# A change to a kernel

A Trainium2 kernel in raw Bass. Each change is traced through the code before it is run; then its result is given, and at the end why.

## The inputs

From the reference program:

~~~python
kernel_name = 'mk_xattn_seq_d2_seqx_r4_7a4cc7'
~~~

The reference program's inputs, by name, type and shape:

~~~text
x: float32 [2, 1024, 256]
ctx_768: float32 [2, 77, 192]
L0_xattn_wq1: float32 [256, 1024]
L0_xattn_wk1: float32 [256, 1024]
L0_xattn_wv1: float32 [256, 1024]
L0_xattn_wo1: float32 [1024, 256]
L0_xattn_bo1: float32 [256]
L0_xattn_wq2: float32 [256, 1024]
L0_xattn_wk2: float32 [192, 1024]
L0_xattn_wv2: float32 [192, 1024]
L0_xattn_wo2: float32 [1024, 256]
L0_xattn_bo2: float32 [256]
L0_xattn_w_ff1: float32 [256, 2048]
L0_xattn_b_ff1: float32 [2048]
L0_xattn_w_ff2: float32 [1024, 256]
L0_xattn_b_ff2: float32 [256]
L0_xattn_g1: float32 [256]
L0_xattn_b1: float32 [256]
L0_xattn_g2: float32 [256]
L0_xattn_b2: float32 [256]
L0_xattn_g3: float32 [256]
L0_xattn_b3: float32 [256]
L1_xattn_ln1_g: float32 [256]
L1_xattn_ln1_b: float32 [256]
L1_xattn_ln2_g: float32 [256]
L1_xattn_ln2_b: float32 [256]
L1_xattn_ln3_g: float32 [256]
L1_xattn_ln3_b: float32 [256]
L1_xattn_sa_wq: float32 [256, 1024]
L1_xattn_sa_wk: float32 [256, 1024]
L1_xattn_sa_wv: float32 [256, 1024]
L1_xattn_sa_wo: float32 [1024, 256]
L1_xattn_sa_bo: float32 [256]
L1_xattn_ca_wq: float32 [256, 1024]
L1_xattn_ca_wk: float32 [192, 1024]
L1_xattn_ca_wv: float32 [192, 1024]
L1_xattn_ca_wo: float32 [1024, 256]
L1_xattn_ca_bo: float32 [256]
L1_xattn_ff_w1: float32 [256, 2048]
L1_xattn_ff_b1: float32 [2048]
L1_xattn_ff_w2: float32 [1024, 256]
L1_xattn_ff_b2: float32 [256]
~~~

## The kernel

This version passes the check below. Parts that the changes do not touch are left out, as marked.

~~~python
import collections
from contextlib import ExitStack
import numpy as np
import concourse.bass as bass
from concourse import mybir
from concourse.alu_op_type import AluOpType as ALU
F32 = mybir.dt.float32
F16 = mybir.dt.float16
ACT = mybir.ActivationFunctionType
AX = mybir.AxisListType
P = 128
BATCH, TOKENS, DIM = 2, 1024, 256
LAYERS = 2
ROUNDS = LAYERS * BATCH
HEADS, DH = 16, 64
INNER = HEADS * DH
CTX, CTX_DIM = 77, 192
FF = 4 * DIM
EPS = 1e-5
PAIRS = HEADS // 2
TILES = TOKENS // P
KC = DIM // P
BLK = 512
BLKS = TOKENS // BLK
W_SCALE = 64.0
W_BACK = 1.0 / W_SCALE
SM_SCALE = DH ** -0.5
Q_BACK = W_BACK * SM_SCALE
VW = 2 * DH + 1
OUT_W = DH + 1
HALF = TILES // 2
KEY_STEPS = TILES // 2
PIECE = 1024
FF_CHUNKS = FF // P
PIECES = 10
GROUPS = TILES // 2
X_HEADS = HEADS // 2
X_HALF = X_HEADS * CTX
X_TILES = 5
X_ROWS = 124
# ... lines 41 to 43 left out
X_RING, X_LAG = 4, 2
X_PARTS = [(i, h) for i in range(X_TILES) for h in range(X_HEADS)
# ... lines 46 to 49 left out
CTX_COLS = 186
def x_offset(i):
    return i * X_STRIDE % CTX
def x_parts(j):
    half, i = divmod(j, X_TILES)
# ... lines 55 to 71 left out
def x_merges(n):
    if n < 3:
        return []
    block, d = divmod(n - 3, X_STEPS)
    return [(block, p) for p in x_pairs(d)]
# ... lines 77 to 83 stand in the diff
def taken(steps):
    return [s for step in steps for s in (step, take(step))]
RING, LAG = 4, 3
SHIFT_STEPS = 4, 1
POLISHED = ((1, 2, 4, 5, 6), (1, 3, 4, 5, 7))
# ... lines 89 to 95 stand in the diff
    return [Step("k", b, par, 0, ahead) for b in range(BLKS)]
def values(par, ahead):
    return [Step("v", b, par, 0, ahead) for b in range(2)]
def maxima(par, head):
    first = [Step("arrive", 0, par, 0, 0)] if head == 0 else []
    tiles = [[Step("max", (t, h), par, head, 0) for h in range(BLKS)] for t in range(TILES)]
    tiles[0] = first + tiles[0]
    for half in range(2):
        last = (half + 1) * HALF - 1
        tiles[last] = tiles[last] + [Step("combine", half, par, head, 0)]
# ... lines 106 to 112 left out
def low(s, par, head, unit):
# ... lines 114 to 119 left out
def self_unit(pair, head):
    par, last, first = pair % 2, pair == PAIRS - 1, pair == 0
    nxt, behind = (((par, 1), (1 - par, 0)), ((1 - par, 0), (1 - par, 1)))[head]
    prv = (par, 0) if head == 1 else (1 - par, 1)
    before = head == 1 or not first
    after = (1 - head) if last else 2
# ... lines 126 to 133 left out
        for at, step in zip((0, 1, 2, 4), queries(1 - par, 1) + key_blocks(1 - par, 1)):
            placed[at].append(step)
    elif not last:
        for at, step in zip((1, 3), values(1 - par, 1)):
            placed[at].append(step)
    if head == 1 and not first:
        for at, h in ((4, 0), (6, 1)):
# ... lines 141 to 164 left out
    for s in range(TILES):
# ... lines 166 to 171 left out
        spread = [peaks[1:2], peaks[2:3], peaks[3:]] if len(peaks) > 2 else [[], peaks[1:], []]
# ... lines 173 to 194 left out
    for name, part in (("q0", q[:1]), ("k0", k[:1]), ("q1 k1", q[1:] + k[1:]), ("v0", v[:1])):
# ... lines 196 to 198 left out
        at = 1 + max(i for i, step in enumerate(tile) if step.kind == "max" and step.step[1] == 0)
# ... lines 200 to 203 left out
    par = (PAIRS - 1) % 2
# ... lines 205 to 210 left out
HIGHS = sum(ALL[k] for k in HIGH)
class Pace:
# ... lines 213 to 216 left out
    def walk(self, do, until=None):
        while self.next < len(STEPS):
            s = STEPS[self.next]
            self.next += 1
            if s.kind == "mark":
                if s.step == until:
                    return
                continue
            if s.kind == "unit":
                self.unit = s.par, s.head
                self.at, self.units = self.units // 2, self.units + 1
            do(s, self.at + s.ahead)
            self.passed[s.kind] += 1
    def here(self, *kinds):
        return sum(self.passed[k] for k in kinds)
    def n(self, *kinds, times=1):
        return (self.round * sum(ALL[k] for k in kinds) + self.here(*kinds)) * times
    def pairs(self, times=1):
# ... lines 235 to 243 left out
    def lows(self, step):
        unit = self.here("unit") - self.back(step)
        by_pool = self.polished(step)
        def mine(u, until=TILES):
# ... lines 248 to 251 left out
        return step.step in polished(self.here("unit") - self.back(step))
def build(nc, io):
    ctx = ExitStack()
    with ctx:
        def sb(name, shape, dtype=F32):
            return ctx.enter_context(nc.sbuf_tensor(name, shape, dtype))
        def ps(name, columns):
            return ctx.enter_context(nc.psum_tensor(name, [P, columns], F32))
        def sem(name):
            return ctx.enter_context(nc.semaphore(name))
# ... lines 262 to 280 left out
        ident16 = sb("ident16", [P, P], F16)
# ... lines 282 to 291 left out
        cT = [[sb(f"cT{b}{i}", [P, 2, CTX_COLS], F16) for i in range(2)] for b in range(BATCH)]
# ... lines 293 to 296 left out
        raw = [sb(f"raw_{e}", [P, PIECE]) for e in ("even", "odd")]
        wp = {kind: sb(f"wp{kind}", [P, 2, 6, P], F16) for kind in "SC"}
        m_at = 6 * PIECE
        wide = [sb(f"wide{i}", [P, m_at + M_WIDTH], F16) for i in range(2)]
        m_all = [w[:, m_at:m_at + M_WIDTH].rearrange("p (c n) -> p c n", c=KC) for w in wide]
        staged = [[sb(f"staged_{a}{i}", [P, TOKENS], F16) for i in range(2)] for a in "qk"]
        qa = [[sb(f"qa{p}{i}", [P, TOKENS], F16) for i in range(2)] for p in range(2)]
        qb = [[sb(f"qb{p}{i}", [P, TOKENS], F16) for i in range(2)] for p in range(2)]
        ka = [[sb(f"ka{p}{i}", [P, TOKENS], F16) for i in range(2)] for p in range(2)]
        kb = [[sb(f"kb{p}{i}", [P, TOKENS], F16) for i in range(2)] for p in range(2)]
        vals = [sb(f"vals{p}", [P, TILES, 2, VW], F16) for p in range(2)]
# ... lines 308 to 315 stand in the diff
        x_next = prob32[:, 2:4, :].rearrange("p s (t d) -> p (s t) d", d=DIM)
        gelu32 = prob32[:, :, 0:BLK]
        inner32 = prob32[:, :, BLK:2 * BLK]
        kd = [sb(f"kd{i}", [P, 2 * CTX], F16) for i in range(2)]
        xv = sb("xv", [P, 2 * len(X_PARTS), VW], F16)
# ... lines 321 to 337 stand in the diff
        params_loaded = sem("params_loaded")
        ctx_high = sem("ctx_high")
        ctx_split = sem("ctx_split")
        raw_loaded = [sem(f"raw_loaded_{e}") for e in ("even", "odd")]
        raw_used = [sem(f"raw_used_{e}") for e in ("even", "odd")]
        raw_scaled = [sem(f"raw_scaled_{e}") for e in ("even", "odd")]
# ... lines 344 to 380 left out
        CREDIT = 1
        held = sem("held")
        block = ctx.enter_context(nc.Block())
        def hold(eng, sem_, value):
            eng.wait_ge(sem_, value)
            eng.sem_inc(held, 1)
        @block.sync
        def _(sp):
            fetched = [0]
            def fetch(g, kind, n):
# ... lines 391 to 393 left out
                if kind == "W":
                    dest, source = raw[e][:, :], io["pieces"][l * PIECES + n, :, :]
                else:
                    dest, source = raw[e][:, 0:6 * P], io["pairs"][(2 * l + (kind == "C")) * PAIRS + n, :, :]
                if i >= 2:
                    sp.wait_ge(raw_used[e], i // 2)
                sp.dma_start(dest, source).then_inc(raw_loaded[e], 16)
            def store(g):
                sp.wait_ge(y_free, (g + 1) * (3 * TILES) + 2)
                sp.dma_start(io["out"][g % BATCH, :, :].rearrange("(t p) d -> p t d", p=P),
                             x[:, :, :]).then_inc(x_stored, 16)
            def load_next(g):
                source = io["x"] if g < BATCH else io["out"]
                sp.dma_start(x_next, source[g % BATCH, :, :].rearrange("(t p) d -> p t d", p=P))\
                  .then_inc(next_loaded, 16)
            def load_rows(l):
                sp.dma_start(rows[:, :, :], io["rows"][bass.ds(l, 1), :, :]
                             .to_broadcast([P, 3, DIM])).then_inc(rows_loaded, 16)
# ... lines 412 to 432 stand in the diff
                        if n < PAIRS:
                            fetch(g, kind, n)
                        elif g + 1 < ROUNDS:
                            fetch(g + 1, kind, n - PAIRS)
                    elif step.kind == "reload" and g:
                        sp.wait_ge(x_stored, g * 16 + CREDIT)
# ... lines 439 to 461 stand in the diff
                pace.walk(do)
            sp.sem_inc(x_stored, CREDIT)
            sp.sem_inc(a.head0_ready, CREDIT)
            sp.sem_inc(a.head1_ready, CREDIT)
            sp.sem_inc(a.row_ready, CREDIT)
            def load_first(p):
                sp.dma_start(x_next[:, 2 * p:2 * (p + 1), :],
                             io["x"][0, 2 * p * P:2 * (p + 1) * P, :].rearrange("(t p) d -> p t d", p=P))\
                  .then_inc(first_loaded[p], 16)
            load_first(0)
            load_first(1)
            fetch(0, "S", 0)
# ... lines 474 to 479 stand in the diff
            load_rows(0)
            fetch(0, "S", 1)
            fetch(0, "W", 0)
            for g in range(ROUNDS):
# ... lines 484 to 486 left out
                if g + 1 < ROUNDS:
                    hold(sp, y_full, g * (3 * TILES) + TILES + 1)
# ... lines 489 to 491 left out
                if g + 1 < ROUNDS:
                    fetch(g + 1, "S", 1)
                    fetch(g + 1, "W", 0)
                    if (g + 1) % BATCH == 0:
                        sp.wait_ge(bias_added, (g + 1) * 3 + CREDIT)
                        load_rows((g + 1) // BATCH)
            for p in range(GROUPS):
                sp.wait_ge(y_free, (ROUNDS * 3 - 1) * TILES + 2 * (p + 1) + 2)
# ... lines 500 to 502 left out
            sp.wait_ge(x_stored, (ROUNDS - 1 + GROUPS) * 16 + CREDIT)
        @block.gpsimd
        def _(pool):
            pool.memset(ident[:, :], 0.0).then_inc(consts_ready, 1)
            pool.memset(eps[:, :], EPS).then_inc(consts_ready, 1)
            pool.memset(minus_half[:, :], -0.5).then_inc(consts_ready, 1)
            pool.wait_ge(consts_ready, 3)
            pool.affine_select(out=ident[:, :], in_=ident[:, :], compare_op=ALU.not_equal, fill=1.0,
                               base=0, pattern=[[-1, P]], channel_multiplier=1).then_inc(consts_ready, 1)
            def constants():
                pool.memset(spread32, 1.0).then_inc(consts_ready, 1)
                pool.memset(mask_full, W_BACK).then_inc(consts_ready, 1)
                pool.wait_ge(consts_ready, 6)
                pool.affine_select(out=spread32, in_=spread32, compare_op=ALU.is_ge, fill=0.0,
                                   base=0, pattern=[[1, X_HALF]], channel_multiplier=-CTX).then_inc(consts_ready, 1)
                for n, (i, h) in enumerate(X_PARTS):
                    before = i * X_STRIDE - h * CTX
                    pool.affine_select(out=mask_full[:, n:n + 1], in_=mask_full[:, n:n + 1], compare_op=ALU.is_ge,
                                       fill=0.0, base=min(before, -1) if i else before, pattern=[[0, 1]],
                                       channel_multiplier=1).then_inc(consts_ready, 1)
                pool.wait_ge(consts_ready, 7 + len(X_PARTS))
                pool.tensor_copy(ident16[:, :], ident[:, :]).then_inc(consts_ready, 1)
                pool.affine_select(out=spread32, in_=spread32, compare_op=ALU.is_ge, fill=0.0,
                                   base=CTX - 1, pattern=[[-1, X_HALF]], channel_multiplier=CTX)\
                    .then_inc(consts_ready, 1)
                for n, (i, h) in enumerate(X_PARTS):
                    pool.affine_select(out=mask[:, n:n + 1], in_=mask_full[:, n:n + 1], compare_op=ALU.is_ge,
                                       fill=0.0, base=(h + 1) * CTX - 1 - i * X_STRIDE, pattern=[[0, 1]],
# ... lines 531 to 537 stand in the diff
                e = i % 2
                hold(pool, raw_loaded[e], (i // 2 + 1) * 16)
# ... lines 540 to 554 stand in the diff
            def split_piece(n):
                at = n % 8
                high, low = [w[:, at * PIECE:(at + 1) * PIECE] for w in wide]
                split(lambda e: raw[e][:, :], high, low, piece_split)
            def norm(index, p):
                two = slice(2 * p, 2 * p + 2)
                pool.wait_ge(moments_ready, index * TILES + 2 * (p + 1))
                pool.tensor_tensor(var_eps[:, two], mean_var[:, two, 1], eps[:, :], ALU.add)\
                    .then_inc(var_ready, 1)
                pool.wait_ge(var_ready, index * GROUPS + (p + 1))
                pool.tensor_tensor(rstd[:, two], var_eps[:, two], minus_half[:, :], ALU.pow)\
                    .then_inc(rstd_ready, 1)
# ... lines 567 to 575 left out
            def attention(g):
                pace = Pace(g)
                def do(step, pair):
# ... lines 579 to 591 left out
                    elif step.kind == "polish":
                        slot = pace.slot(step)
                        pool.wait_ge(a.exp_done, pace.tiles(step) + SCORE_RING)
                        pool.tensor_tensor(prob[1][:, slot, :], prob32[:, slot, :],
                                           prob[0][:, slot, :], ALU.subtract).then_inc(a.polished, 1)
                pace.walk(do)
            def cross(g):
                def polish(n):
                    slot = n % X_RING
                    pool.wait_ge(xexp_done, g * X_ALL + n + 1)
                    pool.tensor_tensor(prob[1][0:X_ROWS, slot, :], prob32[0:X_ROWS, slot, :],
                                       prob[0][0:X_ROWS, slot, :], ALU.subtract).then_inc(xpolished, 1)
                for n in range(X_ALL):
                    if x_by_pool(n):
                        polish(n)
                    if n == 1:
                        add_bias(g * 3 + 1, 1)
                    elif n == 3:
                        hold(pool, y_full, g * (3 * TILES) + TILES)
                        split_piece(8)
# ... lines 612 to 623 stand in the diff
                for p in range(GROUPS):
                    norm(g * 3 + 1, p)
                cross(g)
                for p in range(GROUPS):
                    norm(g * 3 + 2, p)
                add_bias(g * 3 + 2, 2)
                if g + 1 < ROUNDS:
                    for p in range(GROUPS):
                        norm(g * 3 + 3, p)
# ... lines 633 to 636 left out
        def _(pe):
            pe.sem_inc(a.scores_full, CREDIT)
# ... lines 639 to 643 left out
            def attention(g):
                pace = Pace(g)
                b = g % BATCH
                def bank():
                    n = pace.here(*HIGH)
                    if n >= len(first_high):
                        pe.wait_ge(a.work_free, pace.n(*HIGH) + HIGH_RING)
                    elif n >= 4:
                        pe.wait_ge(a.work_free, pace.n(*HIGH) - 3 + HIGH_RING)
# ... lines 653 to 655 left out
                def next_peak():
                    pe.wait_ge(a.peak_free, pace.n(*PEAK) + 1)
                    return self_peaks[pace.here(*PEAK) % PEAK_RING]
                def weight(kind, c, column):
                    return [wp[kind][:, part, column + (c if column == 0 else 2 * c), :] for part in range(2)]
                def do(step, pair):
# ... lines 662 to 695 left out
                    elif step.kind == "cv":
                        out = bank()
                        for k, i in enumerate(sorted({i for i, h in X_PARTS if h // 2 == pair % HALF})):
                            cols = slice(x_offset(i), x_offset(i) + X_ROWS)
                            for c in range(2):
                                last = three(out[0:X_ROWS, k * P:(k + 1) * P],
                                             [cT[b][part][:, c, cols] for part in range(2)],
                                             weight("C", c, 3), c == 0, c == 1)
                        last.then_inc(a.work_full, 1)
                    elif step.kind == "arrive":
                        pe.wait_ge(a.head0_ready, pace.n("arrive", times=8 * MOVES) + (8 * MOVES + CREDIT))
                    elif step.kind == "max":
                        if head == 1 and s == (0, 0):
# ... lines 709 to 722 stand in the diff
                        elif pace.here("score") == 1 and g:
                            pe.wait_ge(y_free, g * (3 * TILES) + 2)
                        pe.wait_ge(a.exp_done, pace.n("score") + 1)
                        out = scores[pace.here("score") % SCORE_RING]
                        q = slice(s // KEY_STEPS * BLK, (s // KEY_STEPS + 1) * BLK)
                        parts = [(slice(k * P, (k + 1) * P), slice(i * BLK, (i + 1) * BLK))
                                 for i in range(2) for k in (2 * (s % KEY_STEPS) + i,)]
                        for keys, at in parts:
                            pe.matmul(out[:, at], ka[par][head][:, keys], qa[par][head][:, q],
                                      start=True, stop=False)
                        if s % KEY_STEPS == 0:
                            pe.wait_ge(a.row_ready, pace.shifts(step) * 16 + CREDIT)
# ... lines 735 to 739 left out
                    elif step.kind == "value":
                        slot = pace.here("value") % RING
                        pe.wait_ge(a.polished if pace.polished(step) else a.refined, pace.lows(step))
                        first = s % KEY_STEPS == 0
# ... lines 744 to 790 left out
            def cross(g, walk):
# ... lines 792 to 815 left out
                def shift(block_):
# ... lines 817 to 825 left out
                def score(n, beside):
# ... lines 827 to 834 left out
                    for i in range(2):
                        half, tile = divmod(2 * d + i, X_TILES)
# ... lines 837 to 846 left out
                    for i in range(2):
                        half, tile = divmod(2 * d + i, X_TILES)
# ... lines 849 to 888 left out
                first, second = (g + 1) * HIGHS - 1 + HIGH_RING, (g + 1) * HIGHS + HIGH_RING
# ... lines 890 to 943 left out
            def feed_forward(g, ahead):
# ... lines 945 to 975 left out
                for t in range(TILES):
                    if t == 0:
                        pe.wait_ge(inner_ready, base + BLKS * FF_CHUNKS + 1)
                    if t % HALF == 0:
                        pe.wait_ge(inner_low, base + (t // HALF + 1) * FF_CHUNKS)
                    beside = {}
                    if ahead and t in (4, 5):
                        names = [f"max{2 * (t - 4) + i}{end}" for i in range(2) for end in (" first", "")]
                        beside = {c: (lambda name=name: ahead(name)) for c, name in zip((0, 2, 4, 6), names)}
                    project(index, t, 6, beside=beside)
                    if ahead:
                        for name in marks.get(t, []):
                            ahead(name)
            pe.wait_ge(consts_ready, 4)
# ... lines 990 to 998 stand in the diff
                cross(g, walk)
                walk = attention(g + 1) if g + 1 < ROUNDS else None
                feed_forward(g, walk)
        @block.scalar
        def _(act):
            act.sem_inc(a.exp_done, SCORE_RING)
            def attention(g):
# ... lines 1006 to 1009 left out
                def do(step, pair):
                    par, head, s = step.par, step.head, step.step
                    if step.kind == "start":
                        act.wait_ge(a.head0_ready, pace.pairs(8 * MOVES) + CREDIT)
                        act.wait_ge(a.head1_ready, pace.pairs(8 * MOVES) + CREDIT)
# ... lines 1015 to 1019 left out
                    elif step.kind == "v":
                        out = bank()
                        if s == 0 and pace.here("v") >= 4:
                            act.wait_ge(a.probs_used, pace.n("v", times=TILES) + (RING - 2 * TILES))
                        act.activation(vals[par][:, 4 * s:4 * (s + 1), :, DH:2 * DH],
                                       out[:, :].rearrange("p (t h d) -> p t h d", h=2, d=DH),
                                       ACT.Copy, scale=W_BACK).then_inc(a.work_high, 1)
# ... lines 1027 to 1030 left out
                    elif step.kind == "ck":
                        out = bank()
                        for h in range(2):
                            mine = slice(h * DH, (h + 1) * DH)
# ... lines 1035 to 1042 left out
                    elif step.kind == "cv":
                        out = bank()
                        mine = [(n, i, h) for n, (i, h) in enumerate(X_PARTS) if h // 2 == pair % HALF]
                        for n, i, h in mine:
                            at = (i - mine[0][1]) * P + h % 2 * DH
                            last = act.activation(xv[0:X_ROWS, pair // HALF * len(X_PARTS) + n, DH:2 * DH],
                                                  out[0:X_ROWS, at:at + DH], ACT.Identity,
                                                  scale=mask[0:X_ROWS, n:n + 1])
                        last.then_inc(a.work_high, 1)
                    elif step.kind == "score":
                        n = pace.here("score")
                        source = scores[n % SCORE_RING][:, :]
# ... lines 1055 to 1060 left out
            def norm(index, p, chunks=range(KC)):
                k, l = index % 3, index // (3 * BATCH)
                if 0 in chunks:
                    act.wait_ge(turned_full, index * GROUPS + (p + 1))
                    if index or p >= 2:
                        act.wait_ge(norm_split, index * GROUPS + (p - 1))
                for c in chunks:
                    source = turn_bank(index, p)[:, 2 * c * P:2 * (c + 1) * P]
                    gain = params[:, l, 2 * k * KC + c:2 * k * KC + c + 1]
                    bias = params[:, l, (2 * k + 1) * KC + c:(2 * k + 1) * KC + c + 1]
                    act.activation(hT[0][:, c, 2 * p * P:2 * (p + 1) * P], source, ACT.Identity,
                                   bias=bias, scale=gain)
                    last = act.activation(t32[:, p % 2, c, :], source, ACT.Identity,
                                          bias=bias, scale=gain)
                if KC - 1 in chunks:
                    last.then_inc(turned_out, 1)
            def cross(g):
# ... lines 1078 to 1083 left out
                def exponential(n):
                    act.wait_ge(xscores_full, g * X_ALL + n + 1)
                    if n >= X_RING:
                        heads, steps = x_used(n - X_RING)
# ... lines 1088 to 1091 left out
                    source = scores[n % 2][0:X_ROWS, :]
# ... lines 1093 to 1100 left out
            def feed_forward(g, ahead):
                index, l = g * 3 + 2, g // BATCH
                base = g * (BLKS * FF_CHUNKS)
                def high(n):
                    s, m = divmod(n, FF_CHUNKS)
                    act.wait_ge(inner_ready, base + (n + 3))
                    act.activation(oT[0][:, m, s * BLK:(s + 1) * BLK], inner32[:, n % 2, :], ACT.Copy,
                                   scale=W_BACK).then_inc(inner_high, 1)
                for n in range(BLKS * FF_CHUNKS):
# ... lines 1110 to 1119 left out
                    if ahead and 8 <= n < 12:
                        norm(index + 1, (n - 8) // 2, [n % 2])
                    elif ahead and n == 13:
                        ahead("q0")
                    elif ahead and n == 14:
                        ahead("k0")
                high(BLKS * FF_CHUNKS - 1)
                if ahead:
                    norm(index + 1, 2)
                    norm(index + 1, 3)
# ... lines 1130 to 1149 stand in the diff
                for p in range(GROUPS):
                    norm(g * 3 + 1, p)
                cross(g)
                for p in range(2):
                    norm(g * 3 + 2, p)
                walk = attention(g + 1) if g + 1 < ROUNDS else None
# ... lines 1156 to 1169 stand in the diff
            dve.sem_inc(a.work_free, HIGH_RING)
            dve.sem_inc(a.outs_free, 1)
            def attention(g):
                pace = Pace(g)
                def next_peak():
                    dve.wait_ge(a.peak_full, pace.n(*PEAK) + 1)
                    return self_peaks[pace.here(*PEAK) % PEAK_RING]
                def do(step, pair):
# ... lines 1178 to 1185 left out
                    if kind in ("q", "k"):
                        parts = staged["qk".index(kind)]
                        cols = slice(s * BLK, (s + 1) * BLK)
                        dve.scalar_tensor_tensor(out=parts[1][:, cols], in0=out[:, :],
                                                 scalar=Q_BACK if kind == "q" else W_BACK,
                                                 in1=parts[0][:, cols], op0=ALU.mult, op1=ALU.subtract)\
                           .then_inc(a.work_free, 1)
                    elif kind == "v":
                        v = vals[par][:, :, :, :].rearrange("p t h w -> p (t h) w")[:, 8 * s:8 * (s + 1), :]
                        dve.scalar_tensor_tensor(out=v[:, :, 0:DH],
                                                 in0=out[:, :].rearrange("p (n d) -> p n d", d=DH),
                                                 scalar=W_BACK, in1=v[:, :, DH:2 * DH],
                                                 op0=ALU.mult, op1=ALU.subtract).then_inc(a.work_free, 1)
                    elif kind == "merge":
                        upper, lower = [oT[i][:, pair, s * BLK:(s + 1) * BLK] for i in range(2)]
                        dve.tensor_tensor(lower, out[:, :], upper, ALU.subtract).then_inc(a.work_free, 1)
                    elif kind == "ck":
                        for h in range(2):
                            mine, cols = slice(h * DH, (h + 1) * DH), slice(h * CTX, (h + 1) * CTX)
                            last = dve.scalar_tensor_tensor(out=kd[1][mine, cols], in0=out[mine, 0:CTX],
                                                            scalar=W_BACK, in1=kd[0][mine, cols],
                                                            op0=ALU.mult, op1=ALU.subtract)
                        last.then_inc(a.work_free, 1)
                    elif kind == "cm":
                        upper, lower = [m[:, :, pair * 2 * CTX:(pair + 1) * 2 * CTX] for m in m_all]
                        dve.scalar_tensor_tensor(out=lower,
                                                 in0=out[:, 0:4 * CTX].rearrange("p (c n) -> p c n", c=KC),
                                                 scalar=W_BACK, in1=upper, op0=ALU.mult, op1=ALU.subtract)\
                           .then_inc(a.work_free, 1)
                    elif kind == "cv":
                        mine = [(n, i, h) for n, (i, h) in enumerate(X_PARTS) if h // 2 == pair % HALF]
                        for n, i, h in mine:
                            at = (i - mine[0][1]) * P + h % 2 * DH
                            v = xv[0:X_ROWS, pair // HALF * len(X_PARTS) + n, :]
                            last = dve.scalar_tensor_tensor(out=v[:, 0:DH], in0=out[0:X_ROWS, at:at + DH],
                                                            scalar=mask[0:X_ROWS, n:n + 1], in1=v[:, DH:2 * DH],
                                                            op0=ALU.mult, op1=ALU.subtract)
                        last.then_inc(a.work_free, 1)
                    elif step.kind == "max":
                        out = next_peak()
                        t, h = s
                        if s == (0, 0) and pace.here("combine"):
                            dve.wait_ge(a.shift_combined, pace.n("combine"))
                        dve.tensor_reduce(minima[:, t, h:h + 1], out[:, :], AX.X, ALU.max, negate=True)\
# ... lines 1230 to 1243 stand in the diff
                        dve.tensor_tensor(prob[1][:, slot, :], prob32[:, slot, :],
                                          prob[0][:, slot, :], ALU.subtract).then_inc(a.refined, 1)
                    elif step.kind == "gather":
                        dve.wait_ge(a.probs_used, pace.n("value") + RING)
                        view = self_outs[:, 0:HALF * OUT_W].rearrange("p (t w) -> p t w", w=OUT_W)
                        inverse = inv[:, s * HALF:(s + 1) * HALF]
                        dve.reciprocal(inverse, view[:, :, DH]).then_inc(a.inverse_ready, 1)
                        dve.wait_ge(a.inverse_ready, pace.n("gather") + 1)
                        dve.tensor_tensor(o_nat[:, par, s * HALF:(s + 1) * HALF, head * DH:(head + 1) * DH],
                                          view[:, :, 0:DH], inverse.unsqueeze(2).to_broadcast([P, HALF, DH]),
                                          ALU.mult).then_inc(a.outs_free, 1)
                return lambda until=None: pace.walk(do, until)
            def moments(index, p):
                source = x if index % 3 else x_next
                for t in (2 * p, 2 * p + 1):
                    dve.bn_stats(stats[:, t, :], source[:, t, :]).then_inc(centred, 1)
# ... lines 1260 to 1262 left out
            def normalise(index, p):
                source = x if index % 3 else x_next
                dve.wait_ge(rstd_ready, index * GROUPS + (p + 1))
                if index or p >= 2:
                    dve.wait_ge(turned_full, index * GROUPS + (p - 1))
                for t in (2 * p, 2 * p + 1):
                    dve.tensor_scalar(xn[:, t % 4, :], source[:, t, :], mean_var[:, t, 0:1], rstd[:, t:t + 1],
                                      ALU.subtract, ALU.mult).then_inc(norm_ready, 1)
            def split(index, p):
                dve.wait_ge(turned_out, index * GROUPS + (p + 1))
# ... lines 1273 to 1282 left out
            def cross(g, walk):
# ... lines 1284 to 1293 left out
                def shift(block_):
# ... lines 1295 to 1396 left out
            def feed_forward(g, ahead):
# ... lines 1398 to 1402 left out
                def low(n):
# ... lines 1404 to 1409 left out
                for n in range(BLKS * FF_CHUNKS):
# ... lines 1411 to 1414 left out
                    dve.scalar_tensor_tensor(out=inner32[:, n % 2, :], in0=four[2 * ((n + 1) % 2)],
                                             scalar=bias_a[:, m:m + 1], in1=gelu32[:, n % 2, :],
                                             op0=ALU.add, op1=ALU.mult).then_inc(inner_ready, 1)
# ... lines 1418 to 1435 left out
                dve.wait_ge(bias_added, index + (1 + CREDIT))
# ... lines 1437 to 1444 left out
                        for name in marks.get(t, []):
                            ahead(name)
            for p in range(GROUPS):
                hold(dve, first_loaded[p], 16)
# ... lines 1449 to 1475 stand in the diff
                feed_forward(g, walk)
def kernel(**inputs):
    import concourse.bacc as bacc
    from concourse.bass_utils import run_bass_kernel_spmd
    def both(a, b):
        return np.stack([np.asarray(inputs[f"L0_xattn_{a}"]), np.asarray(inputs[f"L1_xattn_{b}"])])
    turned = np.asarray(inputs["ctx_768"]).transpose(0, 2, 1)[:, :, np.arange(CTX_COLS) % CTX]
    padded = np.zeros((BATCH, 2 * P, CTX_COLS), turned.dtype)
# ... lines 1484 to 1505 left out
        pairs.append(np.concatenate([q, np.stack([k, v], axis=4).reshape(*k.shape[:3], 4, P)], axis=3))
# ... lines 1507 to 1514 left out
    for name, a in arrays.items():
        feed[f"in_{name}"] = np.ascontiguousarray(a)
        io[name] = nc.dram_tensor(f"in_{name}", a.shape, mybir.dt.from_np(a.dtype), kind="ExternalInput").ap()
    io["out"] = nc.dram_tensor("out_x", (BATCH, TOKENS, DIM), F32, kind="ExternalOutput").ap()
# ... lines 1519 to 1521 left out
~~~

## The check

Each version is built for the chip and then run in the instruction-level simulator with its race detector on. The run must end, and the outputs must be finite and agree with the reference within bounds. A version can fail by a data race, a semaphore race, a deadlock, NaN or inf, wrong values, a read of memory that it has not written, or a refusal by the build. The simulator fills memory that was never written with NaN and refuses most reads of bytes that still belong to an earlier tile.

## Change 1, to the kernel above

~~~diff
--- before.py
+++ after.py
@@ -77,7 +77,7 @@
 X_MERGES = [(b, p) for b in range(BLKS) for p in range(PAIRS)]
 X_LATER = [(HALF + t, g) for t in range(HALF) for g in range(len(PEAK_GROUPS))]
 Step = collections.namedtuple("Step", "kind step par head ahead")
-PEAK = ("max", "shift")
+PEAK = ("max",)
 HIGH = ("q", "k", "v", "merge", "ck", "cm", "cv")
 def take(step):
     return Step("take", (step.kind, step.step), step.par, step.head, step.ahead)
@@ -89,7 +89,6 @@
 FIRST_POLISHED = (0, 1, 2, 3, 4, 5, 6)
 SCORE_RING, PEAK_RING, HIGH_RING = 2, 2, 1
 MOVES = 12
-SHIFT_W = 72
 def queries(par, ahead):
     return [Step("q", b, par, 0, ahead) for b in range(BLKS)]
 def key_blocks(par, ahead):
@@ -308,8 +307,7 @@
         prob32 = sb("prob32", [P, 4, TOKENS])
         prob = [sb(f"prob{i}", [P, 4, TOKENS], F16) for i in range(2)]
         minima = sb("minima", [P, TILES, 2])
-        shift16 = [sb("shift16", [P, SHIFT_W], F16)]
-        shift_rows = sb("shift_rows", [HALF, P], F16)
+        shift16 = [sb(f"shift16{i}", [P, HALF], F16) for i in range(2)]
         inv = sb("inv", [P, TILES])
         o_nat = sb("o_nat", [P, 2, TILES, P])
         oT = [sb(f"oT{i}", [P, PAIRS, TOKENS], F16) for i in range(2)]
@@ -321,17 +319,24 @@
         mask = sb("mask", [P, len(X_PARTS)])
         spread_rows = sb("spread_rows", [P, X_HALF], F16)
         x_shift = sb("x_shift", [P, TILES, HEADS], F16)
-        shift16.append(x_shift[:, :, :].rearrange("p t h -> p (t h)")[:, 0:SHIFT_W])
         x_rows = qa[0]
         spread32 = prob32[:, 0, 0:X_HALF]
         mask_full = prob32[:, 1, 0:len(X_PARTS)]
         c32 = o_nat[:, :, :, :].rearrange("p a b c -> p (a b c)")[:, 0:BATCH * 2 * CTX_COLS]
+        def moves(which, par, head):
+            mine, others = [slice(r, r + DH) for r in (head * DH, (1 - head) * DH)]
+            up, low = [part[mine, :] for part in staged["qk".index(which)]]
+            qa_, qb_, ka_, kb_ = [t[par][head] for t in (qa, qb, ka, kb)]
+            if which == "q":
+                return [(qa_[mine, :], up), (qa_[others, :], up), (qb_[mine, :], low)]
+            return [(ka_[mine, :], up), (ka_[others, :], low), (kb_[mine, :], up)]
         def o_part(s, t):
             return o_nat[:, s % 2, (s // 2 % 2) * HALF + t, :]
         consts_ready = sem("consts_ready")
         ones_ready = sem("ones_ready")
         x_loaded = sem("x_loaded")
         first_loaded = [sem(f"first_loaded{p}") for p in range(GROUPS)]
+        first_weights = sem("first_weights")
         next_loaded = sem("next_loaded")
         rows_loaded = sem("rows_loaded")
         ctx_loaded = sem("ctx_loaded")
@@ -412,21 +417,17 @@
             def attention(g):
                 pace = Pace(g)
                 source = io["x"] if g < BATCH else io["out"]
-                def staged_ready(step):
+                def spread(which, step):
                     hold(sp, a.work_free, pace.n("take") + 1 + HIGH_RING)
                     if step.ahead:
                         sp.wait_ge(a.scores_full, pace.pairs(2 * TILES) + (CREDIT - 4 * TILES))
-                def spread(which, step, heads=(0, 1)):
-                    for head in heads:
-                        mine, others = [slice(r, r + DH) for r in (head * DH, (1 - head) * DH)]
-                        up, low = [part[mine, :] for part in staged["qk".index(which)]]
-                        qa_, qb_, ka_, kb_ = [t[step.par][head] for t in (qa, qb, ka, kb)]
-                        if which == "q":
-                            moves = [(qa_[mine, :], up), (qa_[others, :], up), (qb_[mine, :], low)]
-                        else:
-                            moves = [(ka_[mine, :], up), (ka_[others, :], low), (kb_[mine, :], up)]
-                        for dest, source in moves:
+                    opening = g == 0 and not step.ahead
+                    for head in range(1 if opening else 2):
+                        for dest, source in moves(which, step.par, head):
                             sp.dma_start(dest, source).then_inc((a.head0_ready, a.head1_ready)[head], 16)
+                    if which == "k" and opening:
+                        for dest, source in moves("q", step.par, 1):
+                            sp.dma_start(dest, source).then_inc(a.head1_ready, 16)
                 def do(step, pair):
                     if step.kind == "fetch":
                         kind, n = step.step
@@ -439,23 +440,16 @@
                         sp.dma_start(x[:, :, :], source[g % BATCH, :, :].rearrange("(t p) d -> p t d", p=P))\
                           .then_inc(x_loaded, 16)
                     elif step.kind == "take" and step.step == ("q", BLKS - 1):
-                        staged_ready(step)
-                        spread("q", step, (0, 1) if step.ahead else (0,))
+                        spread("q", step)
                     elif step.kind == "take" and step.step == ("k", BLKS - 1):
-                        staged_ready(step)
-                        if step.ahead:
-                            spread("k", step)
-                        else:
-                            spread("k", step, (0,))
-                            spread("q", step, (1,))
-                            spread("k", step, (1,))
+                        spread("k", step)
                     elif step.kind == "shift":
-                        sp.wait_ge(a.peak_free, pace.n(*PEAK) + 1 + PEAK_RING)
+                        sp.wait_ge(a.shift_combined, pace.n("shift") + 1)
                         row = DH if step.head == 0 else 0
                         cols = slice(step.step * BLK, (step.step + 1) * BLK)
                         sp.dma_start(qb[step.par][step.head][row:row + 1, cols]
-                                     .rearrange("o (t c) -> o t c", t=HALF),
-                                     shift_rows[:, :]).then_inc(a.row_ready, 16)
+                                     .rearrange("o (p t) -> o p t", t=HALF),
+                                     shift16[step.step][:, :]).then_inc(a.row_ready, 16)
                 pace.walk(do, "shift")
                 if g:
                     store(g - 1)
@@ -474,6 +468,7 @@
             sp.dma_start(params[:, :, :], io["params"].rearrange("l p n -> p l n")).then_inc(params_loaded, 16)
             load_first(2)
             load_first(3)
+            hold(sp, first_loaded[2], 16)
             fetch(0, "C", 0)
             sp.dma_start(c32, io["ctx"][:, :]).then_inc(ctx_loaded, 16)
             sp.dma_start(x[:, :, :], io["x"][0, :, :].rearrange("(t p) d -> p t d", p=P)).then_inc(x_loaded, 16)
@@ -531,7 +526,27 @@
                                        channel_multiplier=-1).then_inc(consts_ready, 1)
                 pool.wait_ge(consts_ready, 9 + 2 * len(X_PARTS))
                 pool.tensor_copy(spread_rows[:, :], spread32).then_inc(consts_ready, 1)
-            splits = [0]
+            def second_rows():
+                pool.drain()
+                pool.memset(kb[1][0][DH:DH + 1, :], 1.0)
+                pool.drain()
+                pool.memset(kb[1][1][0:DH, :], 1.0)
+                pool.memset(qb[1][1][0:DH, :], 0.0)
+                pool.drain()
+                pool.memset(vals[1][:, :, :, 2 * DH:VW], 1.0)
+                pool.memset(kd[1][:, :], 0.0)
+            def mask_rows():
+                for half in range(2):
+                    pool.tensor_scalar(xv[:, half * len(X_PARTS):(half + 1) * len(X_PARTS), 2 * DH], mask[:, :],
+                                       W_SCALE, 1.0, ALU.mult, ALU.mult)
+                pool.drain().then_inc(ones_ready, 1)
+            def context_low():
+                hold(pool, ctx_high, 2 * BATCH)
+                for b in range(BATCH):
+                    high, low = [t[:, :, :].rearrange("p c n -> p (c n)") for t in cT[b]]
+                    last = pool.tensor_tensor(low, c32[:, 2 * b * CTX_COLS:2 * (b + 1) * CTX_COLS], high, ALU.subtract)
+                last.then_inc(ctx_split, 1)
+            splits = [1]
             def split(source, high, low, done):
                 i = splits[0]
                 splits[0] += 1
@@ -540,15 +555,9 @@
                 pool.tensor_scalar(high, source(e), W_SCALE, 1.0, ALU.mult, ALU.mult)
                 pool.tensor_scalar(source(e), source(e), W_SCALE, 1.0, ALU.mult, ALU.mult)\
                     .then_inc(raw_scaled[e], 1)
-                pool.wait_ge(raw_scaled[e], i // 2 + 1)
+                pool.wait_ge(raw_scaled[e], i // 2 + (1 if e else 0))
                 pool.tensor_tensor(low, source(e), high, ALU.subtract).then_inc(raw_used[e], 1)
                 pool.drain().then_inc(done, 1)
-            def split_first():
-                high, low = [wp["S"][:, part, :, :].rearrange("p s n -> p (s n)") for part in range(2)]
-                splits[0] += 1
-                pool.wait_ge(raw_scaled[0], 1)
-                pool.tensor_tensor(low, raw[0][:, 0:6 * P], high, ALU.subtract).then_inc(raw_used[0], 1)
-                pool.drain().then_inc(self_split, 1)
             def split_pair(kind):
                 high, low = [wp[kind][:, part, :, :].rearrange("p s n -> p (s n)") for part in range(2)]
                 split(lambda e: raw[e][:, 0:6 * P], high, low, self_split if kind == "S" else cross_split)
@@ -612,12 +621,12 @@
                     elif n == 6:
                         split_piece(9)
             pool.sem_inc(bias_added, CREDIT)
-            norm(0, 0)
-            norm(0, 1)
-            split_first()
-            norm(0, 2)
-            norm(0, 3)
+            second_rows()
+            for p in range(GROUPS):
+                norm(0, p)
             constants()
+            mask_rows()
+            context_low()
             split_pair("C")
             for g in range(ROUNDS):
                 attention(g)
@@ -709,14 +718,10 @@
                             pe.wait_ge(a.head1_ready, pace.n("arrive", times=8 * MOVES) + CREDIT)
                         out = next_peak()
                         t, h = s
-                        pe.matmul(out[:, :], qa[par][head][:, t * P:(t + 1) * P],
+                        first_query = t // HALF * BLK + t % HALF
+                        pe.matmul(out[:, :], qa[par][head][:, first_query:first_query + (P - 1) * HALF + 1:HALF],
                                   ka[par][head][:, h * BLK:(h + 1) * BLK], start=True, stop=True)\
                             .then_inc(a.peak_full, 1)
-                    elif step.kind == "shift":
-                        out = next_peak()
-                        pe.wait_ge(a.shift_combined, pace.n("shift") + 1)
-                        pe.transpose(out[0:SHIFT_W, 0:P // 2].bitcast(F16), shift16[s][:, :], ident16[:, :])\
-                          .then_inc(a.peak_full, 1)
                     elif step.kind == "score":
                         if pace.here("score") == 0:
                             pe.wait_ge(a.work_free, g * HIGHS + len(first_high) + HIGH_RING)
@@ -990,9 +995,8 @@
             for p in range(GROUPS):
                 turn(0, p)
             walk = attention(0)
-            walk("max3")
+            walk("shift")
             pe.wait_ge(consts_ready, 10 + 2 * len(X_PARTS))
-            walk("shift")
             pe.wait_ge(ones_ready, 2)
             hold(pe, ctx_split, 1)
             for g in range(ROUNDS):
@@ -1130,20 +1134,24 @@
             act.wait_ge(consts_ready, 3)
             act.activation(inv[:, 0:2], eps[:, :], ACT.Exp)
             hold(act, raw_loaded[0], 16)
-            first = raw[0][:, 0:6 * P]
-            act.activation(wp["S"][:, 0, :, :].rearrange("p s n -> p (s n)"), first, ACT.Copy, scale=W_SCALE)
-            act.activation(first, first, ACT.Copy, scale=W_SCALE).then_inc(raw_scaled[0], 1)
+            act.activation(wp["S"][:, 0, :, :].rearrange("p s n -> p (s n)"), raw[0][:, 0:6 * P],
+                           ACT.Copy, scale=W_SCALE).then_inc(first_weights, 1)
             act.wait_ge(params_loaded, 16)
             for p in range(GROUPS):
                 norm(0, p)
             walk = attention(0)
-            walk("v1")
-            act.wait_ge(consts_ready, 10 + 2 * len(X_PARTS))
+            walk("k0")
             hold(act, ctx_loaded, 16)
             for b in range(BATCH):
                 for part in range(2):
                     cols = slice((2 * b + part) * CTX_COLS, (2 * b + part + 1) * CTX_COLS)
                     act.activation(cT[b][0][:, part, :], c32[:, cols], ACT.Copy).then_inc(ctx_high, 1)
+            walk("q1 k1")
+            act.wait_ge(a.work_free, 4 + HIGH_RING)
+            for dest, source in moves("k", 0, 1):
+                act.dma_start(dest, source).then_inc(a.head1_ready, 16)
+            walk("v1")
+            act.wait_ge(consts_ready, 10 + 2 * len(X_PARTS))
             hold(act, ctx_split, 1)
             for g in range(ROUNDS):
                 walk()
@@ -1156,14 +1164,12 @@
                 feed_forward(g, walk)
         @block.vector
         def _(dve):
-            def own_rows(p):
-                dve.memset(kb[p][0][DH:DH + 1, :], 1.0)
-                dve.memset(kb[p][1][0:DH, :], 1.0)
-                dve.memset(qb[p][1][0:DH, :], 0.0)
-                dve.memset(vals[p][:, :, :, 2 * DH:VW], 1.0)
-                dve.memset(kd[p][:, :], 0.0)
-                dve.memset(shift16[p][:, :], 0.0)
-            own_rows(0)
+            dve.memset(kb[0][0][DH:DH + 1, :], 1.0)
+            dve.memset(kb[0][1][0:DH, :], 1.0)
+            dve.memset(qb[0][1][0:DH, :], 0.0)
+            dve.memset(vals[0][:, :, :, 2 * DH:VW], 1.0)
+            dve.memset(kd[0][:, :], 0.0)
+            dve.drain().then_inc(ones_ready, 1)
             dve.sem_inc(y_free, 2)
             dve.sem_inc(inner_ready, 2)
             dve.sem_inc(a.peak_free, PEAK_RING)
@@ -1230,14 +1236,10 @@
                            .then_inc(a.peak_free, 1)
                     elif step.kind == "combine":
                         dve.wait_ge(a.peak_free, pace.n(*PEAK) + PEAK_RING)
-                        dve.tensor_reduce(shift16[s][:, 0:HALF], minima[:, s * HALF:(s + 1) * HALF, :],
+                        dve.wait_ge(a.row_ready, pace.n("combine", times=16) + CREDIT)
+                        dve.tensor_reduce(shift16[s][:, :], minima[:, s * HALF:(s + 1) * HALF, :],
                                           AX.X, ALU.min)\
                            .then_inc(a.shift_combined, 1)
-                    elif step.kind == "shift":
-                        out = next_peak()
-                        dve.wait_ge(a.row_ready, pace.n("shift", times=16) + CREDIT)
-                        dve.tensor_copy(shift_rows[:, :], out[0:HALF, 0:P // 2].bitcast(F16))\
-                           .then_inc(a.peak_free, 1)
                     elif step.kind == "refine":
                         slot = pace.slot(step)
                         dve.wait_ge(a.exp_done, pace.tiles(step) + SCORE_RING)
@@ -1449,27 +1451,21 @@
                 moments(0, p)
                 if p:
                     normalise(0, p - 1)
+                if p == 1:
+                    dve.wait_ge(first_weights, 1)
+                    high, low = [wp["S"][:, part, :, :].rearrange("p s n -> p (s n)") for part in range(2)]
+                    dve.scalar_tensor_tensor(out=low, in0=raw[0][:, 0:6 * P], scalar=W_SCALE, in1=high,
+                                             op0=ALU.mult, op1=ALU.subtract).then_inc(raw_used[0], 1)
+                    dve.drain().then_inc(self_split, 1)
                 if p >= 2:
                     split(0, p - 2)
             normalise(0, GROUPS - 1)
             split(0, GROUPS - 2)
             split(0, GROUPS - 1)
-            own_rows(1)
-            dve.drain().then_inc(ones_ready, 1)
             hold(dve, params_loaded, 16)
             walk = attention(0)
             walk("shift")
             dve.wait_ge(consts_ready, 10 + 2 * len(X_PARTS))
-            hold(dve, ctx_high, 2 * BATCH)
-            for b in range(BATCH):
-                high, low = [t[:, :, :].rearrange("p c n -> p (c n)") for t in cT[b]]
-                last = dve.tensor_tensor(low, c32[:, 2 * b * CTX_COLS:2 * (b + 1) * CTX_COLS], high, ALU.subtract)
-            last.then_inc(ctx_split, 1)
-            for half in range(2):
-                dve.tensor_scalar(xv[:, half * len(X_PARTS):(half + 1) * len(X_PARTS), 2 * DH], mask[:, :],
-                                  W_SCALE, None, ALU.mult)
-            dve.drain().then_inc(ones_ready, 1)
-            dve.wait_ge(ones_ready, 2)
             for g in range(ROUNDS):
                 cross(g, walk)
                 walk = attention(g + 1) if g + 1 < ROUNDS else None
~~~

### Trace

1. Diff hunk by hunk.
- `PEAK` loses "shift"; `SHIFT_W` goes. Touches every `pace.n(*PEAK)` and the two-bank peak ring.
- `shift16` becomes two [128, 4] F16 buffers; `shift_rows` and the alias into `x_shift` go.
- `moves()` becomes a shared helper; new semaphore `first_weights`.
- SP: `spread` is rewritten, and the shift DMA reads `shift16` directly into a row of `qb`.
- SP: `hold(sp, first_loaded[2], 16)` before fetch C.
- Pool: `second_rows`, `mask_rows` and `context_low` are added; `splits = [1]`; the `raw_scaled` wait changes; `split_first` goes.
- PE: strided query columns for max, no transpose, start-up walk merged.
- ACT: first weights, context copy moved, three DMAs to `head1_ready`.
- DVE: own rows for parity 0 only, `combine` waits on `row_ready`, low half of the first weights computed here, context and mask work gone.

2. Do the shift values reach the right queries? Max tile t uses `first_query = t // HALF * BLK + t % HALF` with step 4. Tile 0 takes 0, 4, ..., 508; tile 5 takes 513, 517, ..., 1021; tile 7 takes 515, ..., 1023, with slice end 515+508+1 = 1024. So partition p, tile t is position 4p + t%4 of its block. The DMA writes `"o (p t) -> o p t", t=HALF`, which is position 4p + t, from `shift16[s][p, t]`. These agree. The destination is [1, 128, 4] against a source of [128, 4], 512 elements each. The stationary operand's step of 4 elements stays in one partition and is legal.

3. Can `shift16[s]` be overwritten while its DMA still reads it? `combine` waits `row_ready >= pace.n("combine", times=16) + CREDIT`: the first needs 1, the second 17, the third 33. SP's shift waits `shift_combined >= pace.n("shift") + 1`. Shift n is therefore issued only after combine n, which waited for all n earlier DMAs in full. Only one row DMA is in flight, so partial increments from two DMAs cannot mix. The final value before score is still `pace.shifts(step)*16 + CREDIT`.

4. Can that wait deadlock? Combine 1 needs shift 0's DMA, which needs only combine 0 and SP's arrival there. The exact placement of shift steps is left out. The removed lines had `walk("max3")`, the ident16 wait, then `walk("shift")`, so the first unit's shift 0 stands before the "shift" mark. SP therefore reaches it before `store(g - 1)`, whose `y_free` wait depends on later DVE work. `SHIFT_STEPS = 4, 1` suggests shift 0 at step 4 of a unit. No printed line puts an SP wait on later DVE work between combine 1 and shift 0.

5. Peak ring: 16 max steps per unit for 16 units gives 256 per round, even, so bank parity holds across rounds. PE waits `peak_free >= n + 1` against credit 2; each max reduction releases one, and no shift consumer is left. `combine` waits n + 2, meaning every reduction has finished. Counts balance.

6. Row in `qb` against older reads: the DMA follows `shift_combined`, hence this unit's max matmuls, which PE starts and completes in program order after the older scores. Closed.

7. `spread`: in round 0, take ("q",1) sends three q moves for head 0; take ("k",1) sends three k moves for head 0 and three q moves for head 1. ACT adds three k moves for head 1. Each semaphore gets 6*16 = 96 = 8*MOVES, plus 1. For g >= 1 without ahead, both heads go in both steps: 96 each again. PE's first head-1 wait is 97, which only all six DMAs and the credit can meet.

8. Is ACT's DMA source ready? `act.wait_ge(a.work_free, 4 + HIGH_RING)` is 5, the same value SP holds at k1: 3+1+1. The marks run q0, k0, "q1 k1", so k1 is the fourth take. DVE's low reads ACT's high `parts[0]`, so its increment covers both staged halves, provided the left-out wait precedes that read. Reuse of the staging is closed by ACT's "start" waits on both head semaphores. For g >= 1, `qa[0][1]`, shared with `x_rows`, is now written one take earlier; that take still follows PE matmuls issued after cross, and PE completes in order.

9. Raw buffers: fetches are S0 (i=0, even), C0 (1, odd), S1 (2, even), W0 (3, odd). Pool begins at i=1. Waits on `raw_scaled`: i=1 needs 0+1 = 1; i=2 needs 1; i=3 needs 2; i=4 needs 2. Even no longer has ACT's increment, so these match. `raw_used[0]` gets its first increment from DVE, and fetch S1 waits 1 before Pool can see 32 on `raw_loaded[0]`, so the increments are ordered.

10. First weights: ACT writes high, increments `first_weights`; DVE waits 1, forms 64*raw - high, then drains into `self_split`. The raw buffer is no longer scaled in place, so the factor 64 is applied once. Could Pool's later `self_split` increment meet PE's first wait? Pool's S split rewrites `wp["S"]`, so it must follow PE's use; that wait is in left-out lines the change does not touch.

11. Start-up cycle? SP's W0 fetch waits `raw_used[1]`, thus Pool's C split, now behind `context_low`, thus `ctx_high` from ACT after `walk("k0")`. That needs q0 and k0 from PE, norms, and `ctx_loaded`, whose DMA SP issues before W0. Loads 2 and 3 precede the new hold. Pool has done all four norms by then. No edge leads back to SP's attention.

12. Pool's memory: `kb[1]`, `qb[1]`, `vals[1]` column 128 and `kd[1]` are set before the norms. The spread DMAs touch other rows: `kb[1][1]` rows 64 up, `kb[1][0]` rows 0 to 63. DVE's ck writes overlap `kd[1]`; DVE waits `consts_ready` at 10+2*len, incremented by a later Pool instruction. Each Pool core is FIFO, and completion needs all eight cores, as the Trainium skill states on GPSIMD, so the memset is done. Row 0 of `qb[1][1]` is reached through PE's `ones_ready >= 2`, then the max chain.

13. `mask_rows` reads `mask` after Pool's own wait for 9+2*len, which covers every mask select. `ones_ready` gets one from DVE and one from Pool, and 2 needs both. W_SCALE times W_BACK gives 1.

14. `context_low` reads `c32`, an alias of `o_nat`. DVE's gather writes `o_nat` only after `probs_used`, from PE value work after `hold(pe, ctx_split, 1)`. 372 columns per batch, 744 in all, match. All operands are SBUF, legal for Pool.

15. Removed memset of the `x_shift` alias covered only 72 of its 128 columns, padding for the removed transpose, so other users cannot have relied on it for the rest.

16. Weighing: no fault follows from the printed lines. The riskiest new access is the direct DMA from `shift16`, closed by `dve.wait_ge(a.row_ready, pace.n("combine", times=16) + CREDIT)`. The residual risk is a deadlock through hidden step placement. The forecast is that the version passes.

Verdict before the run: it passes the check (chance of passing: 85 in 100).

### Result

The version passed the check. It also gave the right result on a Trainium2 chip.

## Why change 1 passed

A near version failed with a data race:

~~~text
RaceCondition: Serialization hazard (Pool instruction with Q7 core 4 writing SBUF partitions 64-79 then Pool instruction with Q7 core 0 writing SBUF partitions 64-79): the earlier instruction is Pool instruction #47 and engine Pool is only synchronized with Pool instructions through #46 when the current instruction issues; two Q7 cores both reading, or both writing, the same 16 SBUF partitions at the same time can corrupt data and hang the Pool engine (seen on trn2 hardware). Make the Pool engine wait for the earlier instruction's completion before it issues the current one.
Earlier instruction:
[cut]
~~~

From that version to this one:

~~~diff
--- before.py
+++ after.py
@@ -422,8 +422,9 @@
                     if step.ahead:
                         sp.wait_ge(a.scores_full, pace.pairs(2 * TILES) + (CREDIT - 4 * TILES))
-                    for head in range(2 if step.ahead else 1):
+                    opening = g == 0 and not step.ahead
+                    for head in range(1 if opening else 2):
                         for dest, source in moves(which, step.par, head):
                             sp.dma_start(dest, source).then_inc((a.head0_ready, a.head1_ready)[head], 16)
-                    if which == "k" and not step.ahead:
+                    if which == "k" and opening:
                         for dest, source in moves("q", step.par, 1):
                             sp.dma_start(dest, source).then_inc(a.head1_ready, 16)
@@ -527,9 +528,13 @@
                 pool.tensor_copy(spread_rows[:, :], spread32).then_inc(consts_ready, 1)
             def second_rows():
+                pool.drain()
                 pool.memset(kb[1][0][DH:DH + 1, :], 1.0)
+                pool.drain()
                 pool.memset(kb[1][1][0:DH, :], 1.0)
                 pool.memset(qb[1][1][0:DH, :], 0.0)
+                pool.drain()
                 pool.memset(vals[1][:, :, :, 2 * DH:VW], 1.0)
                 pool.memset(kd[1][:, :], 0.0)
+            def mask_rows():
                 for half in range(2):
                     pool.tensor_scalar(xv[:, half * len(X_PARTS):(half + 1) * len(X_PARTS), 2 * DH], mask[:, :],
@@ -617,8 +622,9 @@
                         split_piece(9)
             pool.sem_inc(bias_added, CREDIT)
+            second_rows()
             for p in range(GROUPS):
                 norm(0, p)
             constants()
-            second_rows()
+            mask_rows()
             context_low()
             split_pair("C")
~~~

The change moves the parity-1 memsets to Pool, and `kb[1][0][DH:DH + 1, :]` starts at partition 64. Pool counts its Q7 cores from the operand's start partition, so core 0 writes partition 64 there. In a Pool instruction starting at partition 0, core 4 writes 64-79. The message gives the rule: two cores must not both read, or both write, the same 16 partitions at once; it names partitions, not tensors.

The near version called `second_rows()` after `constants()` without drains. The message's order, core 4 then core 0 on 64-79, fits only that memset as the later instruction. The earlier one is likely `pool.tensor_copy(spread_rows[:, :], spread32)`: the wait before it covers everything older, which matches synchronization through #46 but not #47.

Here the call stands after the 128-partition `affine_select` on `ident`, so moving it would not suffice by itself; the first `pool.drain()` separates the two. The second drain makes the row-64 write finish before the memsets on 0-63, and the third precedes `vals[1]`, where core 4 writes 64-79 again. `norm` and later Pool work printed start at partition 0. In the passing kernel these memsets were DVE work in `own_rows(1)`, so Pool had none starting at 64. Dropping only one drain is not run.

The trace in hindsight. The forecast rests on steps 3, 5, 7 and 9, whose counts stand when redone: waits of 1, 17 and 33, then 256, 97, and 1, 1, 2, 2. The near version's risk was missed, though: step 12 checks the new memsets' rows and readers but never asks which Q7 cores write partitions 64-79, nor what the three `pool.drain()` lines do. Steps 4, 8 and 10 leaned on left-out lines; the simulator's pass settles the deadlock doubt of step 4, and the chip run gave the right result.

To carry over. When memsets move to Pool and one starts at a nonzero partition, map each neighbouring Pool instruction's Q7 cores from its own start partition, and look for a drain or completion wait wherever two different cores touch the same 16 partitions.
